# A change to a kernel

A Trainium2 kernel in raw Bass. Each change is traced through the code before it is run; then its result is given, and at the end why.

## The inputs

From the reference program:

~~~python
kernel_name = 'mk_adaln_attn_ffn_d1_seqx_r8_e46ab3'
~~~

The reference program's inputs, by name, type and shape:

~~~text
x: float32 [32, 32, 512]
itok_B_0_15: int32 [32]
L0_cond_weights: float32 [16, 32, 32]
L0_attn_wq: float32 [512, 4096]
L0_attn_wk: float32 [512, 1024]
L0_attn_wv: float32 [512, 1024]
L0_attn_wo: float32 [4096, 512]
L0_cond2_weights: float32 [16, 32, 32]
L0_ffn_qweight: float32 [512, 512]
L0_ffn_weight_scale: float32 []
L0_ffn_bias: float32 [512]
~~~

## The kernel

This version passes the check below. Parts that the changes do not touch are left out, as marked.

~~~python
from contextlib import ExitStack
import numpy as np
import concourse.bass as bass
from concourse import mybir
F32 = mybir.dt.float32
F32R = mybir.dt.float32r
BF16 = mybir.dt.bfloat16
I32 = mybir.dt.int32
ALU = mybir.AluOpType
ACT = mybir.ActivationFunctionType
AX_X = mybir.AxisListType.X
P = 128
BATCH, T, HID = 32, 32, 512
HEADS, KV, HD = 32, 8, 128
CONDS = 16
REP = HEADS // KV
ROWS = BATCH * T
TILES = ROWS // P
BPT = P // T
KC = HID // P
HALF = ROWS // 2
TPU = TILES // 2
BPU = HALF // T
ITEMS = 1 + REP
SCALE = 1.0 / float(np.sqrt(HD))
MASKED = -1.0e30
FP8_MAX = 448.0
SHIFT = float(2 ** 20)
KEPT, BY_PE = 4, (2, 4, 6)
BY_DVE = (0, 1, 3, 5, 7)
DIVIDED = (2, 1, 4, 3, 6, 5, 7)
CLIPPED = (0, 2, 1, 4, 3, 6, 5, 7)
STORE_ORDER = (0, 1, 3, 2, 4, 5, 6, 7)
LEAST = 1.5 * 2.0 ** 14
C_SVAL, C_CSEL, C_BLOCK, C_COS, C_SIN, C_IDENT, C_TRI = 0, 4, 36, 40, 72, 104, 232
C_FIRST = C_COS
C_WIDTH = C_TRI + T
V_LATE = 7
V_SLOTS = 6
V_BEFORE = (9, 11, 15, 16)
BIAS_ROWS = 33
SOFT_STEPS = 7
PRODUCTS = 7
SUMS = 7
SUM_PRODUCT = (2, 3, 4, 5, 5, 6, 7)
ITEM_SUM = (3, 5, 6, 7)
def constant_table():
# ... lines 48 to 57 left out
    sign = np.where(np.arange(HD) < HD // 2, -1.0, 1.0).astype(np.float32)
    part = np.arange(P)
    table = np.zeros((P, C_WIDTH), np.float32)
    table[:, C_COS:C_COS + T] = np.cos(emb).T
    table[:, C_SIN:C_SIN + T] = np.sin(emb).T * sign[:, None]
    table[:, C_SVAL:C_SVAL + 4] = (P // T) * np.arange(4)[None, :] + part[:, None] // T
    table[:, C_CSEL:C_CSEL + T] = part[:, None] % T == np.arange(T)[None, :]
    table[:, C_BLOCK:C_BLOCK + 4] = part[:, None] // T == np.arange(4)[None, :]
    table[:, C_IDENT:C_IDENT + P] = np.eye(P)
    table[:, C_TRI:C_TRI + T] = np.where(np.arange(T)[None, :] > part[:, None] % T, MASKED, 0.0)
    return table
def build(nc, x, itok, conds, wq, wk, wv, wo, qweight, w_scale, bias, consts, v_mem, out):
    with ExitStack() as ctx:
        def sb(name, shape, dt=F32, area=ctx):
            return area.enter_context(nc.sbuf_tensor(name, shape, dt))
        def sem(name):
            return ctx.enter_context(nc.semaphore(name))
        cst = sb("cst", [P, C_WIDTH])
        ident_bf = sb("ident_bf", [P, P], BF16)
        xacc = sb("xacc", [P, TILES, HID])
        wbd2 = sb("wbd2", [P, TILES, BPT, T])
        wsc = sb("wsc", [P, 1])
        y_max = sb("y_max", [P, TILES])
        f_max = sb("f_max", [P, TILES])
        col = sb("col", [P, 12])
        s_max, s_sum, s_rec = (sb(n, [P, TPU * REP]) for n in ("s_max", "s_sum", "s_rec"))
        ones_r = sb("ones_r", [BIAS_ROWS, P], F32R)
        with ExitStack() as products:
            hT_hi = sb("hT_hi", [P, KC, ROWS], F32R, products)
            hT_lo = sb("hT_lo", [P, KC, ROWS], F32R, products)
            t_hi = sb("t_hi", [P, 4, 2, HALF], F32R, products)
            t_lo = sb("t_lo", [P, 4, 2, HALF], F32R, products)
            with ExitStack() as opening:
                h_full = sb("h_full", [P, KC, ROWS], F32, opening)
                t_full = sb("t_full", [P, 4, 2, HALF], F32, opening)
                selectors = sb("selectors", [P, TILES // 2, 4, 2 * BPT, T], F32, opening)
                wbd1 = sb("wbd1", [P, TILES, BPT, T], F32, opening)
                wcond = sb("wcond", [P, 4, 2 * T], F32, opening)
                tok_i = sb("tok_i", [P, BATCH], I32, opening)
                tok_f = sb("tok_f", [P, BATCH], F32, opening)
                tok_eq = sb("tok_eq", [P, 4, BATCH], F32, opening)
                warm = sb("warm", [P, 512], BF16, opening)
            with ExitStack() as steady:
                q_rot = sb("q_rot", [P, 2, REP, HALF], F32, steady)
                k_rot = sb("k_rot", [P, 2, HALF], F32, steady)
                q_swap = [sb(f"q_swap{i}", [P, HALF], F32, steady) for i in range(2)]
                first_p = sb("first_p", [P, HALF], F32, steady)
                s_nat = [sb(f"s_nat{i}", [P, TPU * REP, T], F32, steady) for i in range(2)]
                second_u = sb("second_u", [P, HALF], F32, steady)
                o_hi = sb("o_hi", [P, TPU, REP * P], F32R, steady)
                o_lo = sb("o_lo", [P, TPU, REP * P], F32R, steady)
                third_u = sb("third_u", [P, HALF], F32, steady)
                wk_hi = sb("wk_hi", [P, KC, HD], F32R, steady)
                w_sum = sb("w_sum", [P, 4, 2, HD], F32, steady)
                s_exp = sb("s_exp", [P, TPU * REP, T], F32, steady)
                p_tr = sb("p_tr", [P, TPU * REP, T], F32, steady)
                v_st = [sb(f"v_st{i}", [P, TPU, HD], F32, steady) for i in range(2)]
                wq_hi = sb("wq_hi", [P, PRODUCTS, 2, HD], F32R, steady)
                wq_lo = sb("wq_lo", [P, PRODUCTS, 2, HD], F32R, steady)
                wk_lo = sb("wk_lo", [P, KC, HD], F32R, steady)
                wo_hi = sb("wo_hi", [P, REP, HID], F32R, steady)
                wo_lo = sb("wo_lo", [P, REP, HID], F32R, steady)
                v_more = [sb(f"v_more{i}", [P, 512], F32, steady) for i in range(2)]
                raw_q = sb("raw_q", [P, 2, KC, 2 * HD], F32, steady)
                raw_k = sb("raw_k", [P, KC, HD], F32, steady)
                raw_o = sb("raw_o", [P, REP, HID], F32, steady)
        w8 = sb("w8", [P, KC, HID], BF16)
        wT = sb("wT", [P, KC, HID], BF16)
        y8 = sb("y8", [P, TILES, HID], BF16)
        raw_w8 = sb("raw_w8", [P, KC, HID])
        y_kept = sb("y_kept", [P, TPU, HID])
        y_divs = sb("y_divs", [P, TILES, HID])
        o2_hi = sb("o2_hi", [P, TPU, REP * P], F32R)
        o2_lo = sb("o2_lo", [P, TPU, REP * P], F32R)
        wo7_hi = sb("wo7_hi", [P, REP, HID], F32R)
        wo7_lo = sb("wo7_lo", [P, REP, HID], F32R)
        bank = [ctx.enter_context(nc.psum_tensor(f"bank{i}", [P, 512], F32)) for i in range(8)]
        a_ps, b_ps, c_ps, d_ps, e_ps, spare_ps = bank[0:6]
        k_ps, one_ps = a_ps, bank[6]
        product_ps = [one_ps, b_ps, c_ps, d_ps, b_ps, c_ps, e_ps]
        item_ps = [k_ps, d_ps, b_ps, c_ps, e_ps]
        o_ps = [c_ps, d_ps, spare_ps, e_ps]
        o2_ps = [b_ps, c_ps, d_ps, e_ps]
        s_ps = [spare_ps, a_ps]
        w_ps = bank[6:8]
        h_ps = bank[0:3]
        sel_ps = [bank[3], bank[4], bank[5], bank[7]]
        v_ps = bank[6:8]
        y_ps = [spare_ps, a_ps, spare_ps, a_ps, b_ps, c_ps, d_ps, e_ps]
        wT_ps = [spare_ps, a_ps]
        f_ps = [spare_ps, a_ps, bank[6], bank[7], b_ps, c_ps, d_ps, e_ps]
        dma_const, dma_cond, dma_cond_w, dma_ffn = (sem(n) for n in ("dma_const", "dma_cond", "dma_cond_w", "dma_ffn"))
        dma_x = [sem(f"dma_x{i}") for i in range(TILES // 2)]
        dma_wv = [sem(f"dma_wv{i}") for i in range(2)]
        dma_v = [sem(f"dma_v{i}") for i in range(V_SLOTS)]
        dma_vst = [sem(f"dma_vst{i}") for i in range(2)]
        dma_q = [sem(f"dma_q{i}") for i in range(2)]
        dma_k, dma_o, dma_out = sem("dma_k"), sem("dma_o"), sem("dma_out")
        const_done, ones_zeroed, warm_done = sem("const_done"), sem("ones_zeroed"), sem("warm_done")
        tok_step, sel_lhs, sel_mm, wbd_done, wbd2_done = (sem(n) for n in ("tok_step", "sel_lhs", "sel_mm", "wbd_done", "wbd2_done"))
        h_mm, h_lo_done, h_kept = sem("h_mm"), sem("h_lo_done"), sem("h_kept")
        t_full_done, t_hi_done, t_lo_done = sem("t_full_done"), sem("t_hi_done"), sem("t_lo_done")
        wv_hi_done, wv_lo_done, v_mm, v_copied = sem("wv_hi_done"), sem("wv_lo_done"), sem("v_mm"), sem("v_copied")
        w_summed, wq_hi_done, wq_lo_done, wk_hi_done, wk_lo_done = (
            sem(n) for n in ("w_summed", "wq_hi_done", "wq_lo_done", "wk_hi_done", "wk_lo_done"))
        wo_hi_done, wo_lo_done = sem("wo_hi_done"), sem("wo_lo_done")
        prod_mm, key_mm, first_kept, sum_done = sem("prod_mm"), sem("key_mm"), sem("first_kept"), sem("sum_done")
        swap_done, rope_cos, rope_mul, rope_done = sem("swap_done"), sem("rope_cos"), sem("rope_mul"), sem("rope_done")
        scores_mm, s_turned, soft_step, exp_done = sem("scores_mm"), sem("s_turned"), sem("soft_step"), sem("exp_done")
        pv_mm, o_hi_done, o_lo_done, wo_mm, acc_done = (sem(n) for n in ("pv_mm", "o_hi_done", "o_lo_done", "wo_mm", "acc_done"))
        w8_scaled, w8_step, wT_mm, wT_done = sem("w8_scaled"), sem("w8_step"), sem("wT_mm"), sem("wT_done")
        pe_sum, act_result, ident_scaled = sem("pe_sum"), sem("act_result"), sem("ident_scaled")
        y_mm, y_copied, y_amax, tail_mm, tail_vec = (sem(n) for n in ("y_mm", "y_copied", "y_amax", "tail_mm", "tail_vec"))
        y_div_done, y_exp_done, y8_sum, y8_done = (
            sem(n) for n in ("y_div_done", "y_exp_done", "y8_sum", "y8_done"))
        bias_step, bias_done, bias_hi_done = (sem(n) for n in ("bias_step", "bias_done", "bias_hi_done"))
        f_mm, f_amax, f_kept, f_step, f_div_done, f_clip, result = (
            sem(n) for n in ("f_mm", "f_amax", "f_kept", "f_step", "f_div_done", "f_clip", "result"))
        x_rows = x.rearrange("(j b) c h -> j (b c) h", b=BPT)
        out_rows = out.rearrange("(j b) c h -> j (b c) h", b=BPT)
        wq_v = wq.rearrange("(c p) n -> p c n", p=P)
        wk_v = wk.rearrange("(c p) n -> p c n", p=P)
        wv_v = wv.rearrange("(c p) n -> p c n", p=P)
        wo_v = wo.rearrange("(h p) n -> p h n", p=P)
        qw_v = qweight.rearrange("(c p) n -> p c n", p=P)
        cond_v = conds.rearrange("(k p) n -> p k n", p=P)
        v_rows = v_mem.rearrange("t p n -> p t n")
        cos_b = cst[:, C_COS:C_COS + T].unsqueeze(1).broadcast_to([P, BPU, T])
        sin_b = cst[:, C_SIN:C_SIN + T].unsqueeze(1).broadcast_to([P, BPU, T])
        ident = cst[:, C_IDENT:C_IDENT + P]
        mask_b = cst[:, C_TRI:C_TRI + T].unsqueeze(1).broadcast_to([P, TPU * REP, T])
# ... lines 189 to 206 left out
        bias_parts = wk_hi[0:BIAS_ROWS].rearrange("p c n -> p (c n)")
        y_div = lambda t: y_divs[:, t, :]
        f_div = lambda t: wv_raw[1][:, t, :] if t < TPU else raw_o[:, t - TPU, :]
        y_exp = lambda t: f_div(t).bitcast(BF16)[:, 0:HID]
        f_keep = lambda t: y_kept[:, t, :]
        scaled_ident = first_p[:, 0:P]
        y_t = lambda t: y_kept[:, t, :] if t < TPU else y_ps[t][:]
        y_sum = [flat(p_tr), flat(s_nat[0])]
        tmp_scaled = [u[:].bitcast(BF16)[:, 0:HID] for u in (second_u, third_u)]
        tmp_sum = first_p[:]
        def left_part(h, i):
            a11, a12 = raw_q[:, h, 0:2, 0:HD], raw_q[:, h, 2:4, 0:HD]
            a22 = raw_q[:, h, 2:4, HD:2 * HD]
            return (a11, w_sum[:, 1], w_sum[:, 2], a12, w_sum[:, 0], a22, w_sum[:, 3])[i]
        def item_out(h, k):
            return k_rot[:, h, :] if k == 0 else q_rot[:, item_row[k - 1], 2 * h + item_head[k - 1], :]
        def unit_of(g, h):
            return (g - 2, 1) if h == 0 else (g - 1, 0)
# ... lines 225 to 227 left out
        def _(sp):
            sp.dma_start(tok_i[:], itok.unsqueeze(0).broadcast_to([P, BATCH])).then_inc(dma_cond, 16)
            sp.dma_start(cst[:, 0:C_FIRST], consts[:, 0:C_FIRST]).then_inc(dma_cond, 16)
            sp.dma_start(wcond[:], cond_v).then_inc(dma_cond_w, 16)
            for t in range(0, TILES, 2):
                sp.dma_start(xacc[:, t:t + 2, :], x_rows[t:t + 2].rearrange("t p h -> p t h")).then_inc(dma_x[t // 2], 16)
# ... lines 234 to 240 left out
            def store_values(i):
                n, t = divmod(i, TILES)
                sp.wait_ge(v_copied, i + 1)
                sp.dma_start(v_mem[t, :, n * 512:(n + 1) * 512], v_slot[i % V_SLOTS]).then_inc(dma_v[i % V_SLOTS], 16)
            def load_pair(g, h):
                sp.dma_start(raw_q[:, h], wq_v[:, :, bass.ds((2 * g + h) * 2 * HD, 2 * HD)]).then_inc(dma_q[h], 16)
            def load_values(g, r):
                sp.dma_start(v_st[r][:], v_rows[:, r * TPU:(r + 1) * TPU, bass.ds(g * HD, HD)]).then_inc(dma_vst[r], 16)
# ... lines 249 to 260 left out
            def half(g, h, last):
                n = 2 * g + h
                if not (isinstance(g, int) and g == KV - 1):
                    sp.wait_ge(wq_lo_done, PRODUCTS * (n + 1))
                    load_pair(g + 1, h)
                    if h == 0:
                        sp.wait_ge(wk_lo_done, g + 1)
                        sp.dma_start(raw_k[:], wk_v[:, :, bass.ds((g + 1) * HD, HD)]).then_inc(dma_k, 16)
                if h == 0 and not (isinstance(g, int) and g < 2):
                    sp.wait_ge(wo_lo_done, (g - 1) * REP)
                    sp.dma_start(raw_o[:], wo_v[:, bass.ds((g - 1) * REP, REP), :]).then_inc(dma_o, 16)
                if not (isinstance(g, int) and n < 2):
                    if not (isinstance(g, int) and n < 4):
                        sp.wait_ge(pv_mm, BPT * (n - 3))
                    load_values(g - 1, h)
# ... lines 276 to 311 left out
        def _(pool):
            def sum_weights(g, h):
                n = 2 * g + h
                pool.wait_ge(dma_q[h], 16 * (g + 1))
                if isinstance(g, int) and n == 0:
                    pool.wait_ge(sel_mm, TILES // 2)
                else:
                    pool.wait_ge(wq_lo_done, PRODUCTS * n)
                a11, a12 = raw_q[:, h, 0:2, 0:HD], raw_q[:, h, 2:4, 0:HD]
                a21, a22 = raw_q[:, h, 0:2, HD:2 * HD], raw_q[:, h, 2:4, HD:2 * HD]
                pool.tensor_tensor(w_sum[:, 0], a21, a22, ALU.add).then_inc(w_summed, 1)
                pool.tensor_tensor(w_sum[:, 2], a11, a21, ALU.subtract).then_inc(w_summed, 1)
                pool.wait_ge(w_summed, 4 * n + 1)
                pool.tensor_tensor(w_sum[:, 1], w_sum[:, 0], a11, ALU.subtract).then_inc(w_summed, 1)
                pool.wait_ge(w_summed, 4 * n + 3)
                pool.tensor_tensor(w_sum[:, 3], a12, w_sum[:, 1], ALU.subtract).then_inc(w_summed, 1)
            def q_low(g, h, i):
                n = PRODUCTS * (2 * g + h) + i
                pool.wait_ge(wq_hi_done, n + 1)
                pool.tensor_tensor(wq_lo[:, i], left_part(h, i), wq_hi[:, i].bitcast(F32), ALU.subtract).then_inc(wq_lo_done, 1)
            def k_low(g):
                pool.wait_ge(wk_hi_done, g + 1)
                pool.tensor_tensor(wk_lo[:], raw_k[:], wk_hi[:].bitcast(F32), ALU.subtract).then_inc(wk_lo_done, 1)
            def wo_low(g, h, lo):
                pool.wait_ge(wo_hi_done, g * REP + h + 1)
                hi = wo7_hi if lo is wo7_lo else wo_hi
                pool.tensor_tensor(lo[:, h, :], raw_o[:, h, :], hi[:, h, :].bitcast(F32), ALU.subtract).then_inc(wo_lo_done, 1)
            def rope_add(g, h, k):
                n = 5 * (2 * g + h) + k
                pool.wait_ge(rope_mul, n + 1)
                pool.tensor_tensor(item_out(h, k), item_out(h, k), q_swap[(h + k) % 2][:], ALU.add).then_inc(rope_done, 1)
            for c in range(KC):
                pool.wait_ge(wv_hi_done, c + 1)
                pool.tensor_tensor(wo_lo[:, c, :], raw_o[:, c, :], wo_hi[:, c, :].bitcast(F32), ALU.subtract).then_inc(wv_lo_done, 1)
            for c in range(KC):
                pool.wait_ge(wv_hi_done, KC + c + 1)
                pool.tensor_tensor(o_lo[:, c, :], wv_raw[1][:, c, :], o_hi[:, c, :].bitcast(F32), ALU.subtract).then_inc(wv_lo_done, 1)
            sum_weights(0, 0)
            for i in range(PRODUCTS):
                q_low(0, 0, i)
            k_low(0)
            def half(g, h, split_wo=None, split_all=None):
                follow = (g, 1) if h == 0 else (g + 1, 0)
                more = not (isinstance(g, int) and g == KV - 1 and h == 1)
                if more:
                    sum_weights(*follow)
                if split_all is not None:
                    for head in range(REP):
                        wo_low(split_all, head, wo_lo)
                if split_wo is not None:
                    wo_low(split_wo, 0, wo_lo)
                    wo_low(split_wo, 1, wo_lo)
                rope_add(g, h, 0)
                if split_wo is not None:
                    wo_low(split_wo, 2, wo_lo)
                    wo_low(split_wo, 3, wo_lo)
                if more:
                    for i in range(4):
                        q_low(*follow, i)
                for k in range(1, 5):
                    rope_add(g, h, k)
                if more:
                    if h == 1:
                        k_low(g + 1)
                    for i in range(4, PRODUCTS):
                        q_low(*follow, i)
            half(0, 0)
            half(0, 1)
            half(1, 0, split_all=0)
            half(1, 1)
            with pool.Fori(2, KV - 1) as g:
                half(g, 0)
                half(g, 1, split_wo=g - 1)
            half(KV - 1, 0)
            half(KV - 1, 1, split_wo=KV - 2)
            for head in range(REP):
                wo_low(KV - 1, head, wo7_lo)
            pool.wait_ge(y8_done, 8)
            pool.tensor_scalar(y_sum[0], y_div(3), LEAST, None, ALU.max)
            pool.wait_ge(f_mm,8)
            pool.wait_ge(f_kept,4)
        @block.scalar
        def _(act):
            def h_high(t):
                act.wait_ge(h_mm, t + 1)
                act.activation(hT_hi[:, :, t * P:(t + 1) * P], h_ps[t % 3][:].rearrange("p (c r) -> p c r", c=KC), ACT.Copy)
            def h_keep(t):
                act.activation(h_full[:, :, t * P:(t + 1) * P], h_ps[t % 3][:].rearrange("p (c r) -> p c r", c=KC),
                               ACT.Copy).then_inc(h_kept, 1)
            def wv_high(c):
                n = c // KC
                act.wait_ge(dma_wv[n], 16)
                act.activation(wv_hi[n][:, c % KC, :], wv_raw[n][:, c % KC, :], ACT.Copy).then_inc(wv_hi_done, 1)
            def t_high(i):
                act.wait_ge(t_full_done, i + 1)
                slot = (0, 2, 1, 3)[i]
                act.activation(t_hi[:, slot], t_full[:, slot], ACT.Copy).then_inc(t_hi_done, 1)
            wv_high(0)
            for t in range(2):
                h_high(t)
                h_keep(t)
            wv_high(1)
            wv_high(2)
            wv_high(3)
            for t in range(2, 4):
                h_high(t)
                h_keep(t)
            for c in range(KC, 2 * KC):
                wv_high(c)
            for t in range(4, 6):
                h_high(t)
                h_keep(t)
            def q_high(g, h, i):
                n = 2 * g + h
                if i in (0, 3, 5):
                    act.wait_ge(dma_q[h], 16 * (g + 1))
                else:
                    act.wait_ge(w_summed, 4 * n + (0, 3, 2, 0, 1, 0, 4)[i])
                if not (isinstance(g, int) and n == 0):
                    act.wait_ge(prod_mm, PRODUCTS * (n - 1) + i + 1)
                act.activation(wq_hi[:, i], left_part(h, i), ACT.Copy).then_inc(wq_hi_done, 1)
            def k_high(g):
                act.wait_ge(dma_k, 16 * (g + 1))
                if not (isinstance(g, int) and g == 0):
                    act.wait_ge(key_mm, 2 * g)
                act.activation(wk_hi[:], raw_k[:], ACT.Copy).then_inc(wk_hi_done, 1)
            def wo_high(g, hi, heads=range(REP)):
                act.wait_ge(dma_o, 16 * (g + 1))
                if isinstance(g, int) and g == 0:
                    act.wait_ge(v_mm, TILES)
                elif hi is wo7_hi:
                    act.wait_ge(scores_mm, 2 * KV)
                else:
                    act.wait_ge(wo_mm, 2 * TPU * g)
                for head in heads:
                    act.activation(hi[:, head, :], raw_o[:, head, :], ACT.Copy).then_inc(wo_hi_done, 1)
            def swap(g, h, k):
                n = 5 * (2 * g + h) + k
                if isinstance(g, int) and n == 0:
                    act.wait_ge(t_lo_done, 4)
                if k == 0:
                    act.wait_ge(key_mm, 2 * g + h + 1)
                else:
                    act.wait_ge(sum_done, SUMS * (2 * g + h) + ITEM_SUM[k - 1])
                if not (isinstance(g, int) and n < 2):
                    act.wait_ge(rope_done, n - 1)
                ps, dst = item_ps[k], q_swap[(h + k) % 2]
                act.activation(dst[0:P // 2, :], ps[P // 2:P, :], ACT.Copy)
                act.activation(dst[P // 2:P, :], ps[0:P // 2, :], ACT.Copy).then_inc(swap_done, 1)
            def keep_first(g, h):
                act.wait_ge(prod_mm, PRODUCTS * (2 * g + h) + 1)
                act.activation(first_p[:], one_ps[:], ACT.Copy).then_inc(first_kept, 1)
            def exponent(g, r):
                u = 2 * g + r
                act.wait_ge(soft_step, SOFT_STEPS * u + 3)
                if isinstance(g, int) and u == 0:
                    act.wait_ge(dma_v[0], 16 * len(range(0, 2 * TILES, V_SLOTS)))
                act.activation(s_exp[:], s_nat[r][:], ACT.Exp, scale=SCALE).then_inc(exp_done, 1)
            def o_high(g, r, b, ps=o_ps, hi=o_hi):
                u = 2 * g + r
                act.wait_ge(pv_mm, BPT * u + b + 1)
                act.activation(by_batch(hi, b), by_tile(ps[b]), ACT.Copy).then_inc(o_hi_done, 1)
            q_high(0, 0, 0)
            for t in range(6, TILES):
# ... lines 476 to 482 left out
            act.wait_ge(dma_const, 32)
            act.activation(ident_bf[:], ident, ACT.Copy).then_inc(const_done, 1)
            def half(g, h, last=None, soft=None, split_wo=None, split_all=None):
                follow = (g, 1) if h == 0 else (g + 1, 0)
                more = not (isinstance(g, int) and g == KV - 1 and h == 1)
                if split_all is not None:
                    wo_high(split_all, wo_hi)
                    exponent(*soft)
                if split_wo is not None:
                    wo_high(split_wo, wo_hi, range(0, 2))
                swap(g, h, 0)
                if last is not None:
                    for b in range(BPT):
                        o_high(*last, b)
                keep_first(g, h)
                if split_wo is not None:
                    wo_high(split_wo, wo_hi, range(2, 4))
                if soft is not None and split_all is None:
                    exponent(*soft)
                if more:
                    for i in range(4):
                        q_high(*follow, i)
                swap(g, h, 1)
                swap(g, h, 2)
                if more:
                    q_high(*follow, 4)
                swap(g, h, 3)
                if more:
                    q_high(*follow, 5)
                swap(g, h, 4)
                if more:
                    q_high(*follow, 6)
                    if h == 1:
                        k_high(g + 1)
# ... lines 517 to 529 left out
            def scale_w8(c):
                act.wait_ge(dma_ffn, 16)
                if c >= 2:
                    act.wait_ge(w8_step, 2 * (c - 1))
                act.activation(tmp_scaled[c % 2], raw_w8[:, c, :], ACT.Abs, scale=SHIFT).then_inc(w8_scaled, 1)
# ... lines 535 to 542 left out
            def y_copy(t):
                act.wait_ge(y_mm, t + 1)
                act.activation(y_t(t), y_ps[t][:], ACT.Copy).then_inc(y_copied, 1)
            act.wait_ge(wo_mm, TPU * (2 * KV - 2))
            for b in range(BPT):
# ... lines 548 to 550 left out
            for n in range(2):
                act.wait_ge(wT_mm, n + 1)
                src = wT_ps[n][:].bitcast(BF16).rearrange("p (a c o) -> p a c o", a=2, c=KC)
                for i in range(2):
                    dst = wT[:, 2 * i:2 * (i + 1), 2 * n * P:2 * (n + 1) * P].rearrange("p c (a o) -> p a c o", a=2)
                    act.activation(dst, src[:, :, 2 * i:2 * (i + 1), :], ACT.Copy).then_inc(wT_done, 1)
            for t in range(TILES):
                if t == 0:
                    act.wait_ge(tail_vec, 5)
                else:
                    act.activation(y_div(t), y_t(t), ACT.Copy, scale=col[:, 1:2]).then_inc(y_div_done, 1)
                act.activation(y_exp(t), y_t(t), ACT.Abs, scale=col[:, 2:3]).then_inc(y_exp_done, 1)
                if t == 1:
                    act.wait_ge(bias_done, 1)
                    act.activation(bias_parts, bias_sc, ACT.Copy).then_inc(bias_hi_done, 1)
            for t in range(KEPT):
                act.wait_ge(f_amax, t + 1)
                act.activation(f_keep(t), f_ps[t][:], ACT.Copy).then_inc(f_kept, 1)
            act.wait_ge(tail_vec, 8)
            act.activation(scaled_ident, ident, ACT.Copy, scale=col[:, 7:8]).then_inc(ident_scaled, 1)
            act.wait_ge(tail_vec, 9)
            act.wait_ge(f_kept, KEPT)
            for t in DIVIDED:
                act.activation(f_div(t), f_keep(t) if t < KEPT else f_ps[t][:], ACT.Copy,
                               scale=col[:, 9:10]).then_inc(f_div_done, 1)
            for n, t in enumerate(BY_PE):
                act.wait_ge(pe_sum, n + 1)
                act.activation(xacc[:, t, :], f_ps[n + 1][:], ACT.Copy).then_inc(act_result, 1)
        @block.tensor
        def _(pe):
            def raise_clock(count):
                for _ in range(count):
                    pe.matmul(bank[7][:], warm[:, 0:P], warm[:], start=True, stop=True)
            pe.wait_ge(warm_done, 1)
            raise_clock(11)
            def select(i):
                pe.wait_ge(sel_lhs, i + 1)
                if i == 0:
                    pe.wait_ge(dma_cond_w, 16)
                for part in range(2):
                    for k in range(4):
                        mm = pe.matmul(sel_ps[i][:, part * 64:(part + 1) * 64], selectors[:, i, k, part * BPT:(part + 1) * BPT, :],
                                       wcond[:, k, :], start=(k == 0), stop=(k == 3))
                mm.then_inc(sel_mm, 1)
            def mix(t):
                pe.wait_ge(wbd_done, t // 2 + 1)
                pe.wait_ge(dma_x[t // 2], 16)
                if t >= 3:
                    pe.wait_ge(h_lo_done, t - 2)
                for c in range(KC):
                    mm = pe.matmul(h_ps[t % 3][:, c * P:(c + 1) * P], xacc[:, t, c * P:(c + 1) * P],
                                   wbd1[:, t, :, :], start=True, stop=True)
                mm.then_inc(h_mm, 1)
            def values(i):
                n, t = divmod(i, TILES)
                hi, lo = wv_hi[n], wv_lo[n]
                if n == 1 and t == 0:
                    pe.wait_ge(wv_lo_done, 2 * KC)
                if i == 0:
                    pe.wait_ge(wbd2_done, TILES // 2)
                pe.wait_ge(h_lo_done, t + 1)
                if i >= 2:
                    pe.wait_ge(v_copied, i - 1)
                rows = slice(t * P, (t + 1) * P)
                for c in range(KC):
                    if i == 0:
                        pe.wait_ge(wv_lo_done, c + 1)
                    pe.matmul(v_ps[i % 2][:], hT_hi[:, c, rows], hi[:, c, :], start=(c == 0), stop=False)
                    pe.matmul(v_ps[i % 2][:], hT_hi[:, c, rows], lo[:, c, :], start=False, stop=False)
                    mm = pe.matmul(v_ps[i % 2][:], hT_lo[:, c, rows], hi[:, c, :], start=False, stop=(c == KC - 1))
                mm.then_inc(v_mm, 1)
            select(0)
            select(1)
# ... lines 624 to 639 left out
            def three_pass(dst, pairs):
                n = len(pairs)
                for i, ((l_hi, l_lo), (r_hi, r_lo)) in enumerate(pairs):
                    pe.matmul(dst, l_hi, r_hi, start=(i == 0), stop=False)
                    pe.matmul(dst, l_hi, r_lo, start=False, stop=False)
                    mm = pe.matmul(dst, l_lo, r_hi, start=False, stop=(i == n - 1))
                return mm
            def product(g, h, i):
                pe.wait_ge(wq_lo_done, PRODUCTS * (2 * g + h) + i + 1)
                r_hi, r_lo = right[i]
                three_pass(product_ps[i][:], [((wq_hi[:, i, c, :], wq_lo[:, i, c, :]), (r_hi[:, c, :], r_lo[:, c, :]))
                                              for c in range(2)]).then_inc(prod_mm, 1)
            def pair(g, h, last):
                n = 2 * g + h
                if isinstance(g, int) and n < 4:
                    pe.wait_ge(v_copied, V_BEFORE[n])
                else:
                    pe.wait_ge(acc_done, TPU * (2 * last[0] + last[1]) - 1)
                product(g, h, 0)
                if isinstance(g, int) and n == 0:
                    pe.wait_ge(t_lo_done, 3)
                elif last is None:
# ... lines 662 to 672 left out
                pe.wait_ge(sum_done, SUMS * n + 2)
                if isinstance(g, int) and n == 0:
                    pe.wait_ge(t_lo_done, 4)
                product(g, h, 5)
# ... lines 677 to 679 left out
            def key(g, h):
                pe.wait_ge(wk_lo_done, g + 1)
                if isinstance(g, int) and 2 * g + h == 0:
                    pe.wait_ge(h_kept, TILES)
                    pe.wait_ge(h_lo_done, TILES)
                else:
                    pe.wait_ge(rope_cos, 5 * (2 * g + h) - 4)
                    if h == 0:
                        pe.wait_ge(s_turned, 2 * g)
                three_pass(k_ps[:], [((wk_hi[:, c, :], wk_lo[:, c, :]), (hT_hi[:, c, half_rows[h]], hT_lo[:, c, half_rows[h]]))
                                     for c in range(KC)]).then_inc(key_mm, 1)
            def scores(g, r):
                if r == 0:
                    pe.wait_ge(rope_done, 5 * (2 * g + 2))
                for j in range(TPU):
                    for b in range(BPT):
                        cols = slice((j * BPT + b) * T, (j * BPT + b + 1) * T)
                        mm = pe.matmul(s_ps[r][T * b:T * (b + 1), j * P:(j + 1) * P], k_rot[:, r, cols], q_rot[:, r, :, cols],
                                       start=True, stop=True)
                mm.then_inc(scores_mm, 1)
            def attend(g, r, ps=o_ps):
                u = 2 * g + r
                pe.wait_ge(dma_vst[r], 16 * (g + 1))
                pe.wait_ge(soft_step, SOFT_STEPS * (u + 1))
                for j in range(TPU):
                    for b in range(BPT):
                        own = slice(T * b, T * (b + 1))
                        mm = pe.matmul(ps[b][:, j * P:(j + 1) * P], v_st[r][own, j, :], p_tr[own, j * REP:(j + 1) * REP, :],
                                       start=True, stop=True)
                        if j == TPU - 1:
                            mm.then_inc(pv_mm, 1)
            def project_out(g, r, j, left=(o_hi, o_lo), weights=(wo_hi, wo_lo)):
                n = TPU * (2 * g + r) + j
                if j == 0:
                    pe.wait_ge(wo_lo_done, REP * (g + 1))
                    pe.wait_ge(o_lo_done, BPT * (2 * g + r + 1))
                if isinstance(g, int) and n < 2:
                    pe.wait_ge(v_copied, 2 * TILES)
                else:
                    pe.wait_ge(acc_done, n - 1)
                three_pass(w_ps[j % 2][:],
                           [((left[0][:, j, h * P:(h + 1) * P], left[1][:, j, h * P:(h + 1) * P]),
                             (weights[0][:, h, :], weights[1][:, h, :])) for h in range(REP)]).then_inc(wo_mm, 1)
            def half(g, h, last=None, fill=(), fill_last=()):
                n = 2 * g + h
                key(g, h)
                if last is not None:
                    pe.wait_ge(rope_cos, 5 * n)
                    attend(*last)
                pair(g, h, last)
                if last is not None or fill:
                    pe.wait_ge(first_kept, n + 1)
                for i in fill:
                    values(i)
                if last is not None:
                    project_out(*last, 0)
                    project_out(*last, 1)
                    project_out(*last, 2)
                if h == 1:
                    scores(g, 0)
                    scores(g, 1)
                for i in fill_last:
                    values(i)
                if last is not None and not (isinstance(g, int) and n == 2 * KV - 1):
                    project_out(*last, 3)
            half(0, 0, fill=late[0])
# ... lines 746 to 753 left out
            def mix2(t):
                pe.wait_ge(acc_done, TPU * 2 * (KV - 1) + t + 1)
                if t in (2, 3):
                    pe.wait_ge(y_copied, t - 1)
                for c in range(KC):
                    mm = pe.matmul(y_ps[t][:, c * P:(c + 1) * P], xacc[:, t, c * P:(c + 1) * P],
                                   wbd2[:, t, :, :], start=True, stop=True)
                mm.then_inc(y_mm, 1)
            def turn_w8():
                pe.wait_ge(w8_step, 2 * KC)
                pe.wait_ge(const_done, 1)
                pe.wait_ge(y_copied, TPU)
                pe.wait_ge(y_amax, TPU)
                for c in range(KC):
                    dst = wT_ps[c // 2][:].bitcast(BF16)
                    for d in range(KC):
                        mm = pe.transpose(dst[:, (c % 2) * 512 + d * P:(c % 2) * 512 + (d + 1) * P],
                                          w8[:, c, d * P:(d + 1) * P], ident_bf[:])
                    if c % 2:
                        mm.then_inc(wT_mm, 1)
            pe.wait_ge(rope_cos, 5 * 2 * KV)
            attend(KV - 2, 1, o2_ps)
# ... lines 776 to 799 left out
            def spread_max(n):
                ps = w_ps[1] if n == 0 else f_ps[0]
                pe.wait_ge(tail_vec, 5 * n + 1)
                pe.matmul(ps[:, 0:P], col[:, 4 * n:4 * n + 1].broadcast_to([P, P]), ident,
                          start=True, stop=True).then_inc(tail_mm, 1)
            def hold_clock(dst, count):
                for _ in range(count):
                    pe.matmul(dst, w8[:, 0, 0:P], w8[:, 0, :], start=True, stop=True)
# ... lines 808 to 810 left out
            for t in range(TILES):
                if t == 0:
                    pe.wait_ge(wT_done, KC)
                    pe.wait_ge(y8_done, 1)
                    for c in range(KC):
                        pe.matmul(f_ps[t][:], y8[:, t, c * P:(c + 1) * P], wT[:, c, :], start=(c == 0), stop=False)
                    pe.wait_ge(bias_done, 2)
                    pe.matmul(f_ps[t][:], ones_r[:], bias_parts, start=False, stop=True).then_inc(f_mm, 1)
                else:
                    pe.wait_ge(y_exp_done, t + 1)
                    hold_clock(f_ps[t][:], 1)
                    pe.matmul(f_ps[t][:], ones_r[:], bias_parts, start=True, stop=False)
                    pe.wait_ge(y8_done, t + 1)
                    for c in range(KC):
                        mm = pe.matmul(f_ps[t][:], y8[:, t, c * P:(c + 1) * P], wT[:, c, :], start=False,
                                       stop=(c == KC - 1))
                    mm.then_inc(f_mm, 1)
            def place_old(n):
                pe.wait_ge(f_kept, n + 2)
                for c in range(KC):
                    part = slice(c * P, (c + 1) * P)
                    pe.matmul(f_ps[n + 1][:, part], ident, xacc[:, BY_PE[n], part], start=(c == 0), stop=False)
# ... lines 833 to 837 left out
            for n, t in enumerate(BY_PE):
                pe.wait_ge(f_clip, CLIPPED.index(t) + 1)
                for c in range(KC):
                    part = slice(c * P, (c + 1) * P)
                    mm = pe.matmul(f_ps[n + 1][:, part], scaled_ident, f_div(t)[:, part], start=False, stop=(c == KC - 1))
                mm.then_inc(pe_sum, 1)
        @block.vector
        def _(dve):
# ... lines 846 to 857 left out
            def select_pair(i):
                eq_b = tok_eq[:, :, 2 * i * BPT:2 * (i + 1) * BPT].unsqueeze(3).broadcast_to([P, 4, 2 * BPT, T])
                dve.tensor_tensor(selectors[:, i], eq_b, csel_b, ALU.mult).then_inc(sel_lhs, 1)
            def spread_blocks(i, w):
                src = sel_ps[i][:, 0:2 * 64].rearrange("p (t w d) -> p t w d", w=2, d=T)[:, :, w, :]
                dst = (wbd1 if w == 0 else wbd2)[:, 2 * i:2 * i + 2]
                return dve.tensor_tensor(dst, src.unsqueeze(2).broadcast_to([P, 2, BPT, T]), block_b, ALU.mult)
            def spread_first(i):
                dve.wait_ge(sel_mm, i + 1)
                spread_blocks(i, 0).then_inc(wbd_done, 1)
            def h_low(t):
                dve.wait_ge(h_kept, t + 1)
                cols = slice(t * P, (t + 1) * P)
                dve.tensor_tensor(hT_lo[:, :, cols], h_ps[t % 3][:].rearrange("p (c r) -> p c r", c=KC),
                                  hT_hi[:, :, cols].bitcast(F32), ALU.subtract).then_inc(h_lo_done, 1)
            def v_copy(i):
                dve.wait_ge(v_mm, i + 1)
                if i >= V_SLOTS:
                    dve.wait_ge(dma_v[i % V_SLOTS], 16 * (i // V_SLOTS))
                dve.tensor_copy(v_slot[i % V_SLOTS], v_ps[i % 2][:]).then_inc(v_copied, 1)
            def t_sum(i):
                r0, r1 = half_rows
                if i == 0:
                    dve.wait_ge(h_kept, TILES)
                elif i >= 2:
                    dve.wait_ge(t_full_done, (0, 0, 1, 3)[i])
                slot = (0, 2, 1, 3)[i]
                a, b = ((h_full[:, 0:2, r1], h_full[:, 0:2, r0]), (h_full[:, 2:4, r1], h_full[:, 0:2, r1]),
                        (h_full[:, 2:4, r1], t_full[:, 0]), (t_full[:, 1], h_full[:, 2:4, r0]))[i]
                dve.tensor_tensor(t_full[:, slot], a, b, ALU.subtract).then_inc(t_full_done, 1)
            def t_low(i):
                dve.wait_ge(t_hi_done, i + 1)
                slot = (0, 2, 1, 3)[i]
                dve.tensor_tensor(t_lo[:, slot], t_full[:, slot], t_hi[:, slot].bitcast(F32), ALU.subtract).then_inc(t_lo_done, 1)
            select_pair(0)
            select_pair(1)
# ... lines 894 to 948 left out
            def rope(g, h, k):
                n = 5 * (2 * g + h) + k
                b = (h + k) % 2
                dve.wait_ge(swap_done, n + 1)
                if not (isinstance(g, int) and g == 0):
                    dve.wait_ge(scores_mm, 2 * g)
                dve.tensor_tensor(by_t(item_out(h, k)), by_t(item_ps[k][:]), cos_b, ALU.mult).then_inc(rope_cos, 1)
                dve.tensor_tensor(by_t(q_swap[b][:]), by_t(q_swap[b][:]), sin_b, ALU.mult).then_inc(rope_mul, 1)
            def turn_scores(g, r):
                dve.wait_ge(scores_mm, 2 * g + r + 1)
                if not (isinstance(g, int) and g == 0):
                    dve.wait_ge(soft_step, SOFT_STEPS * (2 * g + r - 1))
                dve.transpose(flat(s_nat[r]), s_ps[r][:]).then_inc(s_turned, 1)
# ... lines 962 to 990 left out
            def o_low(g, r, b, ps=o_ps, hi=o_hi, lo=o_lo):
                u = 2 * g + r
                dve.wait_ge(o_hi_done, BPT * u + b + 1)
                dve.tensor_tensor(by_batch(lo, b), by_tile(ps[b]), by_batch(hi, b).bitcast(F32),
                                  ALU.subtract).then_inc(o_lo_done, 1)
            def accumulate(g, r, j):
                n = TPU * (2 * g + r) + j
                tile = r * TPU + j
                dve.wait_ge(wo_mm, n + 1)
                dve.tensor_tensor(xacc[:, tile, :], xacc[:, tile, :], w_ps[j % 2][:], ALU.add).then_inc(acc_done, 1)
            def half(g, h, last=None, weights=None, fill=(), fill_last=(), soft_first=None):
                def soft_part(*steps):
                    if weights is not None:
                        for step in steps:
                            soft(*weights, step)
                def add_out(j):
                    if last is not None:
                        accumulate(*last, j)
                soft_part(0, 1, 2)
                rope(g, h, 0)
                if last is not None:
                    for b in range(BPT):
                        o_low(*last, b)
                block_sum(g, h, 0)
                block_sum(g, h, 1)
                block_sum(g, h, 2)
                soft_part(3)
                block_sum(g, h, 3)
                soft_part(4)
                block_sum(g, h, 4)
                rope(g, h, 1)
                block_sum(g, h, 5)
                rope(g, h, 2)
                block_sum(g, h, 6)
                rope(g, h, 3)
                add_out(0)
                for i in fill[0:1]:
                    v_copy(i)
                rope(g, h, 4)
                soft_part(5)
                for i in fill[1:]:
                    v_copy(i)
                add_out(1)
                soft_part(6)
                add_out(2)
                if h == 1:
                    turn_scores(g, 0)
                    turn_scores(g, 1)
                if soft_first is not None:
                    for step in range(3):
                        soft(*soft_first, step)
                for i in fill_last:
                    v_copy(i)
                if not (isinstance(g, int) and 2 * g + h == 2 * KV - 1):
                    add_out(3)
                if soft_first is not None:
                    for step in range(3, SOFT_STEPS):
                        soft(*soft_first, step)
# ... lines 1049 to 1058 left out
            def round_w8(c):
                dve.wait_ge(w8_scaled, c + 1)
                scaled, plain = tmp_scaled[c % 2], raw_w8[:, c, :]
                if c > 0:
                    dve.wait_ge(w8_step, 2 * c)
                dve.scalar_tensor_tensor(out=tmp_sum, in0=scaled, scalar=LEAST, in1=plain, op0=ALU.max,
                                         op1=ALU.add).then_inc(w8_step, 1)
                dve.wait_ge(w8_step, 2 * c + 1)
                dve.scalar_tensor_tensor(out=w8[:, c, :], in0=scaled, scalar=LEAST, in1=tmp_sum, op0=ALU.max,
                                         op1=ALU.subtract).then_inc(w8_step, 1)
            def y_largest(t):
                dve.wait_ge(y_mm if t >= TPU else y_copied, t + 1)
                dve.tensor_reduce(y_max[:, t:t + 1], y_t(t), AX_X, ALU.max,
                                  apply_absolute_value=True).then_inc(y_amax, 1)
# ... lines 1073 to 1111 left out
            def spread_largest(n, per_tile, ready):
                ps = w_ps[1] if n == 0 else f_ps[0]
                dve.wait_ge(ready, TILES)
                dve.tensor_reduce(col[:, 4 * n:4 * n + 1], per_tile[:], AX_X, ALU.max).then_inc(tail_vec, 1)
                dve.wait_ge(tail_mm, n + 1)
                dve.tensor_reduce(col[:, 4 * n:4 * n + 1], ps[:, 0:P], AX_X, ALU.max).then_inc(tail_vec, 1)
                dve.wait_ge(tail_vec, 5 * n + 2)
                return col[:, 4 * n:4 * n + 1]
            amax = spread_largest(0, y_max, y_amax)
            dve.tensor_scalar(col[:, 3:4], amax, 1e-12, 1.0 / FP8_MAX, ALU.max, ALU.mult).then_inc(tail_vec, 1)
            dve.wait_ge(tail_vec, 3)
            dve.reciprocal(col[:, 1:2], col[:, 3:4]).then_inc(tail_vec, 1)
            dve.wait_ge(tail_vec, 4)
            dve.tensor_scalar(col[:, 2:3], col[:, 1:2], SHIFT, None, ALU.mult).then_inc(tail_vec, 1)
            def f_largest(t):
                dve.wait_ge(f_mm, t + 1)
                dve.tensor_reduce(f_max[:, t:t + 1], f_ps[t][:], AX_X, ALU.max,
                                  apply_absolute_value=True).then_inc(f_amax, 1)
            dve.tensor_scalar(y_div(0), y_t(0), col[:, 1:2], None, ALU.mult).then_inc(bias_step, 1)
            dve.tensor_scalar(col[:, 8:9], col[:, 3:4], wsc[:, 0:1], None, ALU.mult).then_inc(bias_step, 1)
            dve.wait_ge(bias_step, 2)
            dve.reciprocal(col[0:BIAS_ROWS, 10:11], col[0:BIAS_ROWS, 8:9]).then_inc(bias_step, 1)
            for t in range(TILES):
# ... lines 1135 to 1138 left out
                if t >= 2:
                    dve.wait_ge(y8_done, t - 1)
                dve.wait_ge(y_exp_done, t + 1)
                dve.scalar_tensor_tensor(out=y_sum[t % 2], in0=y_exp(t), scalar=LEAST, in1=y_div(t), op0=ALU.max,
# ... lines 1143 to 1147 left out
                elif t == 1:
# ... lines 1149 to 1151 left out
                    dve.tensor_tensor(bias_parts[low], bias_sc[low], bias_parts[low].bitcast(F32),
                                      ALU.subtract).then_inc(bias_done, 1)
                else:
                    f_largest(t - 2)
                dve.wait_ge(y8_sum, t + 1)
                dve.scalar_tensor_tensor(out=y8[:, t, :], in0=y_exp(t), scalar=LEAST, in1=y_sum[t % 2], op0=ALU.max,
                                         op1=ALU.subtract).then_inc(y8_done, 1)
            f_largest(TILES - 2)
            f_largest(TILES - 1)
            amax = spread_largest(1, f_max, f_amax)
            dve.tensor_scalar(col[:, 7:8], amax, col[:, 5:6], 1e-12 / FP8_MAX, ALU.mult, ALU.max).then_inc(tail_vec, 1)
            dve.wait_ge(tail_vec, 8)
            dve.reciprocal(col[:, 6:7], col[:, 7:8]).then_inc(f_step, 1)
            dve.wait_ge(f_step, 1)
            dve.tensor_scalar(col[:, 9:10], col[:, 6:7], col[:, 8:9], None, ALU.mult).then_inc(tail_vec, 1)
            def clip(t):
                n = DIVIDED.index(t) + 1
                dve.wait_ge(f_div_done, n)
                dve.tensor_scalar(f_div(t), f_div(t), FP8_MAX, -FP8_MAX, ALU.min, ALU.max).then_inc(f_clip, 1)
            def add_back(t):
                dve.wait_ge(f_clip, CLIPPED.index(t) + 1)
                dve.scalar_tensor_tensor(out=xacc[:, t, :], in0=f_div(t), scalar=col[:, 7:8], in1=xacc[:, t, :],
                                         op0=ALU.mult, op1=ALU.add).then_inc(result, 1)
            dve.wait_ge(f_kept, 1)
            dve.wait_ge(tail_vec, 9)
            dve.tensor_scalar(f_div(0), f_keep(0), col[:, 9:10], FP8_MAX, ALU.mult, ALU.min).then_inc(f_step, 1)
            dve.wait_ge(f_step, 2)
            dve.tensor_scalar(f_div(0), f_div(0), -FP8_MAX, None, ALU.max).then_inc(f_clip, 1)
            clip(2)
            clip(1)
# ... lines 1182 to 1191 left out
_INS = ["x", "itok_B_0_15", "conditions", "L0_attn_wq", "L0_attn_wk", "L0_attn_wv", "L0_attn_wo",
        "L0_ffn_qweight", "L0_ffn_weight_scale", "L0_ffn_bias"]
def kernel(**inputs):
# ... lines 1195 to 1206 left out
    for name, a in arrays.items():
        args.append(nc.dram_tensor(name, a.shape, mybir.dt.from_np(a.dtype), kind="ExternalInput").ap())
    v_mem = nc.dram_tensor("values_0", (TILES, P, KV * HD), F32, kind="Internal").ap()
    out = nc.dram_tensor("out_0", (BATCH, T, HID), F32, kind="ExternalOutput").ap()
# ... lines 1211 to 1214 left out
~~~

## The check

Each version is built for the chip and then run in the instruction-level simulator with its race detector on. The run must end, and the outputs must be finite and agree with the reference within bounds. A version can fail by a data race, a semaphore race, a deadlock, NaN or inf, wrong values, a read of memory that it has not written, or a refusal by the build. The simulator fills memory that was never written with NaN and refuses most reads of bytes that still belong to an earlier tile.

## Change 1, to the kernel above

~~~diff
--- before.py
+++ after.py
@@ -90,7 +90,10 @@
             with ExitStack() as opening:
                 h_full = sb("h_full", [P, KC, ROWS], F32, opening)
                 t_full = sb("t_full", [P, 4, 2, HALF], F32, opening)
-                selectors = sb("selectors", [P, TILES // 2, 4, 2 * BPT, T], F32, opening)
+                selectors = sb("selectors", [P, TILES // 2, 4, 2 * BPT, T], BF16, opening)
+                wrest = sb("wrest", [P, 4, 2 * T], F32, opening)
+                wpart = [sb(f"wpart{i}", [P, 4, 2 * T], BF16, opening) for i in range(3)]
+                unused = sb("unused", [P, 1408], F32, opening)
                 wbd1 = sb("wbd1", [P, TILES, BPT, T], F32, opening)
                 wcond = sb("wcond", [P, 4, 2 * T], F32, opening)
                 tok_i = sb("tok_i", [P, BATCH], I32, opening)
@@ -155,6 +158,7 @@
         dma_k, dma_o, dma_out = sem("dma_k"), sem("dma_o"), sem("dma_out")
         const_done, ones_zeroed, warm_done = sem("const_done"), sem("ones_zeroed"), sem("warm_done")
         tok_step, sel_lhs, sel_mm, wbd_done, wbd2_done = (sem(n) for n in ("tok_step", "sel_lhs", "sel_mm", "wbd_done", "wbd2_done"))
+        wpart_done, wrest_done = sem("wpart_done"), sem("wrest_done")
         h_mm, h_lo_done, h_kept = sem("h_mm"), sem("h_lo_done"), sem("h_kept")
         t_full_done, t_hi_done, t_lo_done = sem("t_full_done"), sem("t_hi_done"), sem("t_lo_done")
         wv_hi_done, wv_lo_done, v_mm, v_copied = sem("wv_hi_done"), sem("wv_lo_done"), sem("v_mm"), sem("v_copied")
@@ -340,6 +344,10 @@
                 n = 5 * (2 * g + h) + k
                 pool.wait_ge(rope_mul, n + 1)
                 pool.tensor_tensor(item_out(h, k), item_out(h, k), q_swap[(h + k) % 2][:], ALU.add).then_inc(rope_done, 1)
+            pool.wait_ge(wpart_done, 1)
+            pool.tensor_tensor(wrest[:], wcond[:], wpart[0][:], ALU.subtract).then_inc(wrest_done, 1)
+            pool.wait_ge(wpart_done, 2)
+            pool.tensor_tensor(wpart[2][:], wrest[:], wpart[1][:], ALU.subtract).then_inc(wpart_done, 1)
             for c in range(KC):
                 pool.wait_ge(wv_hi_done, c + 1)
                 pool.tensor_tensor(wo_lo[:, c, :], raw_o[:, c, :], wo_hi[:, c, :].bitcast(F32), ALU.subtract).then_inc(wv_lo_done, 1)
@@ -386,10 +394,6 @@
             half(KV - 1, 1, split_wo=KV - 2)
             for head in range(REP):
                 wo_low(KV - 1, head, wo7_lo)
-            pool.wait_ge(y8_done, 8)
-            pool.tensor_scalar(y_sum[0], y_div(3), LEAST, None, ALU.max)
-            pool.wait_ge(f_mm,8)
-            pool.wait_ge(f_kept,4)
         @block.scalar
         def _(act):
             def h_high(t):
@@ -406,6 +410,10 @@
                 act.wait_ge(t_full_done, i + 1)
                 slot = (0, 2, 1, 3)[i]
                 act.activation(t_hi[:, slot], t_full[:, slot], ACT.Copy).then_inc(t_hi_done, 1)
+            act.wait_ge(dma_cond_w, 16)
+            act.activation(wpart[0][:], wcond[:], ACT.Copy).then_inc(wpart_done, 1)
+            act.wait_ge(wrest_done, 1)
+            act.activation(wpart[1][:], wrest[:], ACT.Copy).then_inc(wpart_done, 1)
             wv_high(0)
             for t in range(2):
                 h_high(t)
@@ -585,12 +593,13 @@
             raise_clock(11)
             def select(i):
                 pe.wait_ge(sel_lhs, i + 1)
-                if i == 0:
-                    pe.wait_ge(dma_cond_w, 16)
-                for part in range(2):
-                    for k in range(4):
-                        mm = pe.matmul(sel_ps[i][:, part * 64:(part + 1) * 64], selectors[:, i, k, part * BPT:(part + 1) * BPT, :],
-                                       wcond[:, k, :], start=(k == 0), stop=(k == 3))
+                for n in range(3):
+                    pe.wait_ge(wpart_done, n + 1)
+                    for part in range(2):
+                        for k in range(4):
+                            mm = pe.matmul(sel_ps[i][:, part * 64:(part + 1) * 64],
+                                           selectors[:, i, k, part * BPT:(part + 1) * BPT, :], wpart[n][:, k, :],
+                                           start=(n == 0 and part == 0 and k == 0), stop=(n == 2 and part == 1 and k == 3))
                 mm.then_inc(sel_mm, 1)
             def mix(t):
                 pe.wait_ge(wbd_done, t // 2 + 1)
~~~

### Trace

1. The hunks, in order.
 - Allocation: `selectors` becomes BF16; `wrest`, `wpart[0..2]` and `unused` are added after it in area `opening`.
 - Semaphores: `wpart_done` and `wrest_done` are added.
 - Pool: two `tensor_tensor` ops go ahead of the `wv_lo` loops, touching `wcond`, `wrest`, `wpart`.
 - Pool: the tail is removed (waits on `y8_done`, `f_mm`, `f_kept`, and one write of `y_sum[0]`).
 - ACT: two `Copy` activations go before `wv_high(0)`, with waits on `dma_cond_w` and `wrest_done`.
 - PE: `select` drops the `dma_cond_w` wait, runs three passes over `wpart[n]`, and changes its start/stop flags on banks 3, 4, 5, 7.

2. Sizes, per partition. The old `selectors` is 4·4·8·32 = 4096 elements, 16384 B. The new one is 8192 B, `wrest` 4·64·4 = 1024, three `wpart` of 512 = 1536, `unused` 1408·4 = 5632. The sum is 16384 B. So `wbd1`, `wcond`, `tok_*` and `warm` keep their addresses, and the space total is unchanged. Two more semaphores on roughly 115 stay below the 256 on the core, of which some are reserved.

3. What `steady` lays over this span, offsets from the start of `opening`. `h_full` and `t_full` take 0–32768, so the changed span is 32768–49152. In `steady`, `q_rot` 16384, `k_rot` 4096, `q_swap` 4096, `first_p` 2048, `s_nat` 4096 and `second_u` 2048 also reach 32768. Then `o_hi` is 32768–40960 and `o_lo` 40960–49152. Pair i of `selectors` was 4096 B, with pairs 0, 1 under `o_hi` and 2, 3 under `o_lo`. Now each pair is 2048 B and all four lie under `o_hi`. `wrest` is 40960–41984 and the three `wpart` 41984–43520, under `o_lo[:, 0]` and `o_lo[:, 1]`.

4. Can ACT's early use of `o_hi` hit `selectors` 2 or 3 before PE has read them? `wv_high(4..7)` writes the second `wv_hi`, which Pool reads as `o_hi[:, c, :]`, 2048 B each: chunk 2 falls on pair 2, chunk 3 on pair 3. In ACT order these come after `h_high(3)`, hence after `act.wait_ge(h_mm, 4)`, and after `act.wait_ge(dma_wv[n], 16)`. The PE lines that place `select(2)` and `select(3)` are left out. The old overlap supplies the bound: Pool wrote `o_lo[:, 2]` and `o_lo[:, 3]` over old pair 3 after only `pool.wait_ge(wv_hi_done, KC + c + 1)`, and Pool's earlier waits were all on `wv_hi_done`. Everything Pool knew there was what ACT knew just before `wv_high(4)`, plus four `wv_high` ops that wait on the same `dma_wv[1]`. The version before the change is clean under the race detector, so PE's `select(3)` read must precede that ACT point. The new ACT writes start from the same point, so the order carries over.

5. Does the same point protect `wpart` from Pool's `o_lo` writes? The last reader is `select(3)`, reading all three parts. Pool's `o_lo[:, 0]` waits `wv_hi_done >= 5`, which is after the ACT point of step 4. Covered. `wrest` has readers ACT (wpart[1]) and Pool (wpart[2]): ACT's read is over once Pool passes `wpart_done >= 2`; Pool's own ends with the third `wpart_done` increment, which PE waits for before `sel_mm`, hence before that point too.

6. The new handshake, value by value. ACT waits `dma_cond_w` 16, writes `wpart[0]`, `wpart_done` = 1. Pool waits 1, writes `wrest`, `wrest_done` = 1. ACT waits 1, writes `wpart[1]`, `wpart_done` = 2. Pool waits 2, writes `wpart[2]`, `wpart_done` = 3. Two engines increment `wpart_done`; could a wait be met by another increment? Each one is issued only after the previous value is reached, so 1, 2 and 3 each have one source. Pool rereads its own `wrest`, which the Trainium skill's GPSIMD page warns about only across partitions of different cores; here the chain through `wrest_done`, ACT and `wpart_done` covers it in any case. ACT reads the Pool-written `wrest` after `wrest_done`.

7. Can this chain stall? ACT's first wait needs only an SP DMA queued third, with no wait printed before it. Pool needs ACT's first activation, ACT needs Pool's first op. Neither has an earlier item that needs `sel_mm`. PE's `select(0)` then needs 3, which arrives. `sel_lhs` comes from DVE, which is independent of these. No cycle.

8. `wcond` readers move from PE to ACT and Pool. Pool's read of `wcond` follows `wpart_done >= 1`, which follows ACT's `dma_cond_w` wait. The overlay there is `w_sum` (53248–57344), first written by `sum_weights(0, 0)` after `pool.wait_ge(sel_mm, TILES // 2)`. Both readers had finished before `wpart_done` 2, so that write is ordered.

9. PSUM flags. For pair i: n=0, part 0, k=0 has `start=True`; all other 23 matmuls have it False. Part 1 begins in columns 64–127 with no start of its own: does it add to old data? The skill's PSUM page gives the clear as the whole 2 KiB bank on the written quadrants, and the output is 4·32 = 128 partitions, so all four quadrants. Part 1's bits are clear: n=0, k=0 overwrites and sets them, and later matmuls add. At n=1, part 0 finds its bits set and adds. No second start wipes either half. For bank 7 the `raise_clock` matmuls leave set bits across 512 columns, and `select(3)`'s start clears them. The only stop is on the last matmul, in part 1; part 0 gets none. On the chip `last_mm` has no effect, and `place_old` with the BY_PE loop already forms a bank-wide group with a first start and a last stop over different columns. `mm.then_inc(sel_mm, 1)` sits on the final matmul, and matmuls complete in order, so DVE reads complete sums.

10. Values. `selectors` is an equality flag times `csel` (0 or 1), exact in BF16. The remainder `wcond - wpart[0]` is exact in fp32, `wpart[1]` takes the next 8 bits and `wpart[2]` the last; their sum recovers fp32 to about 24 bits. The product with 0/1 is exact and PSUM adds in fp32, so the result matches the fp32 version closely.

11. Legality. Both matmul operands are BF16, output fp32 in PSUM, 64 columns of a bank. Shapes: `wpart[n][:, k, :]` is [128, 64], the stationary slice [128, 4, 32]. Pool's ops have all operands in SBUF, mixed fp32 and BF16; the Trainium skill does not state a bar on mixed inputs, and `scalar_tensor_tensor` on DVE already mixes `y_exp` BF16 with fp32. There is no reduction in low precision. `unused` is never read.

12. The removed Pool tail. It incremented nothing, and its `y_sum[0]` write had no required reader. The `y8_done` wait gated only that write, and the `f_mm` and `f_kept` waits came after it; `f_kept` and `f_mm` still have their PE, ACT and DVE waiters. No order is lost for another engine.

13. Weighing. No fault emerges. The riskiest access is `wv_high(6)` and `wv_high(7)` writing `o_hi` over pairs 2 and 3 of the shrunken `selectors`; `act.wait_ge(h_mm, t + 1)` at t = 3, together with the old Pool overlap, closes it. Residual doubt rests on left-out PE and SP lines and on mixed dtypes in Pool. The forecast is that the version will pass.

Verdict before the run: it passes the check (chance of passing: 91 in 100).

### Result

The version passed the check.

## Why change 1 passed

A near version failed with a data race:

~~~text
RaceCondition: Single-core race (core 0)
WRITE(o_lo) without proper synchronization with prior op READ(wbd1) which is PE instruction #148, but this WRITE is only synchronized with PE instructions through #123.
Prior Instruction I-1568 :  PE Matmult wait:S[h_lo_done]>=2 out=[dt.float32@bank1_set:[[512, 128], [1, 128]]] in=[dt.float32@wbd1_set+512:[[1024, 128], [1, 128]], dt.float32@xacc_set+2048:[[4096, 128], [1, 128]]] start_tensor_calc=True stop_tensor_calc=True tile_size=(128, 128) tile_position=(0, 0) 
[cut]
~~~

From that version to this one:

~~~diff
--- before.py
+++ after.py
@@ -92,8 +92,9 @@
                 t_full = sb("t_full", [P, 4, 2, HALF], F32, opening)
                 selectors = sb("selectors", [P, TILES // 2, 4, 2 * BPT, T], BF16, opening)
+                wrest = sb("wrest", [P, 4, 2 * T], F32, opening)
+                wpart = [sb(f"wpart{i}", [P, 4, 2 * T], BF16, opening) for i in range(3)]
+                unused = sb("unused", [P, 1408], F32, opening)
                 wbd1 = sb("wbd1", [P, TILES, BPT, T], F32, opening)
                 wcond = sb("wcond", [P, 4, 2 * T], F32, opening)
-                wrest = sb("wrest", [P, 4, 2 * T], F32, opening)
-                wpart = [sb(f"wpart{i}", [P, 4, 2 * T], BF16, opening) for i in range(3)]
                 tok_i = sb("tok_i", [P, BATCH], I32, opening)
                 tok_f = sb("tok_f", [P, BATCH], F32, opening)
~~~

The place that could most easily have broken is the early reuse of `opening` bytes by Pool's `o_lo[:, c, :]` writes. Pool reaches them after `pool.wait_ge(wv_hi_done, KC + c + 1)`. ACT issues those `wv_high` ops after `h_high(3)`, whose wait is `h_mm` 4, so the printed chain covers `mix(0)` to `mix(3)` only. The deciding rule comes from the code: what lies under `o_lo` must have no reader after that point.

Offsets follow the allocation order, counted from the start of `opening`. `o_lo` is 40960 to 49152. In the near version `wbd1` came straight after the 8192 B `selectors`, at 40960 to 45056. The message's read has `wbd1_set+512`, `xacc_set+2048`, bank1 and `h_lo_done` >= 2. All four fit `mix(4)`, with bytes from 43008, which is `o_lo[:, 1]`. The write is likely c = 1; the message gives no index.

Here `wrest` (1024), `wpart` (1536) and `unused = sb("unused", [P, 1408], F32, opening)` (5632) fill the 8192 B. `wbd1` stays at 49152, past `o_lo`, as in the first kernel. `wrest` and `wpart` now lie under `o_lo`. PE reads only `wpart` of the two, last in `select(3)`, whose place is left out; `wrest` is read by ACT and Pool before `wpart_done` reaches 3, which `select` waits for. The old kernel's `selectors` pairs 2 and 3 lay under `o_lo` behind the same waits, and it passed.

On a chip. No chip run of this version is shown, and a pass in the simulator leaves that open.

The trace in hindsight. The forecast was right. Step 2 decided it ("`wbd1`, `wcond`, `tok_*` and `warm` keep their addresses"), but it never said what `wbd1` would meet without `unused`; step 13 ranked `o_hi` over `selectors` as riskiest, while the near run failed on `o_lo` over `wbd1`. False: step 2, "roughly 115": the printed declarations give 91 semaphores, 93 with the two new ones, so they still stay below the 256 on the core, of which some are reserved. Steps 4 and 5 rest on the unprinted place of `select(3)` and infer it from the old overlap. The pass settles, for the simulator, that order and Pool's mixed fp32 and BF16 operands.

To carry over. When a buffer in an overlaid area shrinks, recompute the offset of every later buffer in that area, and for each new overlap compare its last reader with what the overlaying write has waited for. An allocation that nothing reads may be the padding that keeps them apart.
